# A change to a kernel

A Trainium2 kernel in Tile for eight cores. Each change is traced through the code before it is run; then its result is given, and at the end why.

## The inputs

From the reference program:

~~~python
kernel_name = 'mk_prb_d1_jaxref_r8_8ea115'
_drawn_inputs = setup_float32
def setup_float32(seed: int=0):
    np.random.seed(seed)
    _w = jnp.asarray
    def _L0_attn_setup():
        import jax, jax.numpy as jnp
        import numpy as np
        N_EMBD = 128
        N_HEAD = 16
        HEAD_DIM = N_EMBD // N_HEAD
        LATENT_DIM = N_EMBD // 2
        B, T = (4, 256)
        key = jax.random.key(0)
        ks = jax.random.split(key, 5)
        def init(k, fan_in, fan_out):
            bound = 1.0 / np.sqrt(fan_in)
            return jax.random.uniform(k, (fan_in, fan_out), jnp.float32, -bound, bound)
        return {'x': jax.random.normal(ks[0], (B, T, N_EMBD), jnp.float32), 'Wc_down': init(ks[1], N_EMBD, LATENT_DIM), 'Wq_up': init(ks[2], LATENT_DIM, N_EMBD), 'Wkv_up': init(ks[3], LATENT_DIM, 2 * HEAD_DIM), 'Wc_proj': init(ks[4], N_EMBD, N_EMBD)}
    _L0_attn_in = _L0_attn_setup()
    def _L0_ffn_setup():
        import jax, jax.numpy as jnp
        import numpy as np
        B, S, D, F, E, NS, K = (2, 128, 128, 512, 8, 8, 2)
        FS = F // NS
        key = jax.random.key(0)
        ks = jax.random.split(key, 8)
        scale = 0.02
        return {'hidden_states': jax.random.normal(ks[0], (B, S, D), jnp.float32), 'gate_W': jax.random.normal(ks[1], (E, D), jnp.float32) * scale, 'w1_e': jax.random.normal(ks[2], (E, D, F), jnp.float32) * scale, 'w3_e': jax.random.normal(ks[3], (E, D, F), jnp.float32) * scale, 'w2_e': jax.random.normal(ks[4], (E, F, D), jnp.float32) * scale, 'w1_s': jax.random.normal(ks[5], (NS, D, FS), jnp.float32) * scale, 'w3_s': jax.random.normal(ks[6], (NS, D, FS), jnp.float32) * scale, 'w2_s': jax.random.normal(ks[7], (NS, FS, D), jnp.float32) * scale}
    _L0_ffn_in = _L0_ffn_setup()
    _d = {'L0_attn_x': _L0_attn_in['x'], 'L0_attn_Wc_down': _L0_attn_in['Wc_down'], 'L0_attn_Wq_up': _L0_attn_in['Wq_up'], 'L0_attn_Wkv_up': _L0_attn_in['Wkv_up'], 'L0_attn_Wc_proj': _L0_attn_in['Wc_proj'], 'L0_ffn_gate_W': _L0_ffn_in['gate_W'], 'L0_ffn_w1_e': _L0_ffn_in['w1_e'], 'L0_ffn_w3_e': _L0_ffn_in['w3_e'], 'L0_ffn_w2_e': _L0_ffn_in['w2_e'], 'L0_ffn_w1_s': _L0_ffn_in['w1_s'], 'L0_ffn_w3_s': _L0_ffn_in['w3_s'], 'L0_ffn_w2_s': _L0_ffn_in['w2_s']}
    _x0 = _d['L0_attn_x']
    _d['L0_attn_x'] = jax.random.normal(jax.random.fold_in(jax.random.key(0), 1), (8, 512, 128), dtype=_x0.dtype)
    del _x0
    return _d
def setup_float32(seed=0):
    import zlib
    import numpy as np
    out = dict(_drawn_inputs(seed))
    spreads = {}
    factors = {'L0_attn_Wc_down': 2.803,
     'L0_attn_Wq_up': 8.0,
     'L0_attn_Wkv_up': 2.872,
     'L0_attn_Wc_proj': 2.883,
     'L0_ffn_gate_W': 8.0,
     'L0_ffn_w1_e': 8.0,
     'L0_ffn_w3_e': 8.0,
     'L0_ffn_w2_e': 8.0,
     'L0_ffn_w1_s': 8.0,
     'L0_ffn_w3_s': 8.0,
     'L0_ffn_w2_s': 8.0}
    for name, (base, spread) in spreads.items():
        noise = np.random.default_rng([zlib.crc32(name.encode()), seed]).standard_normal(out[name].shape)
        drawn = base * np.exp(spread * noise) if base else spread * noise
        out[name] = jnp.asarray(drawn.astype(out[name].dtype))
    for name, factor in factors.items():
        out[name] = (out[name] * factor).astype(out[name].dtype)
    return out
def setup_inputs():
    return {k: jnp.asarray(v).astype(jnp.bfloat16) for k, v in setup_float32(0).items()}
~~~

## The kernel

This version passes the check below.

~~~python
import numpy as np
import ml_dtypes
import concourse.bass as bass
import concourse.tile as tile
from concourse import mybir
F32 = mybir.dt.float32
BF = mybir.dt.bfloat16
ALU = mybir.AluOpType
ACTF = mybir.ActivationFunctionType
AX = mybir.AxisListType
CAP = 64
NS = 32
SHIFT = 55.0
SCALE = float(1.0 / np.sqrt(8.0))
def input_shard_spec():
    return {"L0_attn_x": (("core_a", "core_b", "hbm"), None, None)}
def _consts():
    p = np.arange(128)
    c = {}
    c["ident"] = np.eye(128)
    c["kmask"] = (p[:, None] // 8 == np.arange(16)[None, :]).astype(np.float64)
    s = np.arange(NS)
    c["cmask"] = np.where(s[None, :] > p[:, None], -1e30, 0.0)
    c["tri"] = (p[:, None] < p[None, :]).astype(np.float64)
    c["iota"] = np.tile(np.arange(1, CAP + 1), (128, 1))
    c["kone"] = np.tile(((p % 32 == 16) | (p % 32 == 17)).astype(np.float64)[None, :], (128, 1))
    names = list(c)
    offs, o = {}, 0
    for n in names:
        offs[n] = (o, c[n].shape[1])
        o += c[n].shape[1]
    b = np.concatenate([c[n] for n in names], axis=1).astype(ml_dtypes.bfloat16)
    f = np.zeros((128, 2), np.float32)
    f[:, 0] = np.where((p % 32 >= 8) & (p % 32 < 16), -1.0, 0.0)
    f[:, 1] = 1e-5
    return b, f, offs
def kernel(tc, ins, outs):
    nc = tc.nc
    x = ins["L0_attn_x"]
    wd, wq, wkv, wp = (ins["L0_attn_" + n] for n in ("Wc_down", "Wq_up", "Wkv_up", "Wc_proj"))
    gw = ins["L0_ffn_gate_W"]
    w1, w3, w2 = (ins["L0_ffn_" + n] for n in ("w1_e", "w3_e", "w2_e"))
    w1s, w3s, w2s = (ins["L0_ffn_" + n] for n in ("w1_s", "w3_s", "w2_s"))
    out = outs[0]
    cb, cf, offs = _consts()
    cb_d = nc.inline_tensor(cb, name="cb")
    cf_d = nc.inline_tensor(cf, name="cf")
    from contextlib import ExitStack
    es = ExitStack()
    with es:
        cp = es.enter_context(tc.sbuf_pool(name="cp", bufs=1))
        wk = es.enter_context(tc.sbuf_pool(name="wk", bufs=2))
        pp = es.enter_context(tc.sbuf_pool(name="pp", bufs=3))
        ps = es.enter_context(tc.psum_pool(name="ps", bufs=4))
        def m(shape=(128, 512), dt=F32):
            return ps.tile(list(shape), dt, tag="m", name="m")
        def big(shape):
            return ps.tile(list(shape), F32, tag="s2", name="s2", bufs=2)
        x_sb = cp.tile([128, 4, 128], BF, name="x_sb")
        nc.sync.dma_start(out=x_sb[:], in_=x[0].rearrange("(p i) d -> p i d", i=4))
        cbs = cp.tile([128, cb.shape[1]], BF, name="cbs")
        nc.sync.dma_start(out=cbs[:], in_=cb_d[:, :])
        wd_sb = cp.tile([128, 64], BF, name="wd_sb")
        nc.sync.dma_start(out=wd_sb[:], in_=wd[:, :])
        C = {n: cbs[:, o:o + w] for n, (o, w) in offs.items()}
        cfs = cp.tile([128, 2], F32, name="cfs")
        nc.sync.dma_start(out=cfs[:], in_=cf_d[:, :])
        wqkv = cp.tile([64, 144], BF, name="wqkv")
        nc.scalar.dma_start(out=wqkv[:, 0:128], in_=wq[:, :])
        nc.scalar.dma_start(out=wqkv[:, 128:144], in_=wkv[:, :])
        gw_sb = cp.tile([8, 128], BF, name="gw_sb")
        w1s_sb = cp.tile([128, 8, 64], BF, name="w1s_sb")
        w3s_sb = cp.tile([128, 8, 64], BF, name="w3s_sb")
        nc.sync.dma_start(out=w1s_sb[:], in_=w1s.rearrange("n d f -> d n f"))
        nc.sync.dma_start(out=w3s_sb[:], in_=w3s.rearrange("n d f -> d n f"))
        nc.sync.dma_start(out=gw_sb[:], in_=gw[:, :])
        w2s_sb = cp.tile([128, 4, 128], BF, name="w2s_sb")
        nc.sync.dma_start(out=w2s_sb[:], in_=w2s.rearrange("n f d -> (n f) d").rearrange("(p o) d -> p o d", o=4))
        wp_sb = cp.tile([128, 128], BF, name="wp_sb")
        nc.sync.dma_start(out=wp_sb[:], in_=wp[:, :])
        w1_sb = cp.tile([128, 8, 512], BF, name="w1_sb")
        w3_sb = cp.tile([128, 8, 512], BF, name="w3_sb")
        w2_sb = cp.tile([128, 8, 4, 128], BF, name="w2_sb")
        for q in range(4):
            e0, e1 = 2 * q, 2 * q + 2
            nc.sync.dma_start(out=w1_sb[:, e0:e1, :], in_=w1[e0:e1].rearrange("e d f -> d e f"))
            nc.sync.dma_start(out=w3_sb[:, e0:e1, :], in_=w3[e0:e1].rearrange("e d f -> d e f"))
        for q in range(4):
            e0, e1 = 2 * q, 2 * q + 2
            nc.sync.dma_start(out=w2_sb[:, e0:e1, :, :], in_=w2[e0:e1].rearrange("e (p o) d -> p e o d", o=4))
        eps = cp.tile([128, 1], F32, name="eps")
        nc.gpsimd.memset(eps[:], 1e-5)
        scr = cp.tile([128, 2], F32, name="scr")
        nc.vector.memset(scr[:], 1.0)
        nc.scalar.activation(out=scr[:, 0:1], in_=scr[:, 1:2], func=ACTF.Sqrt)
        dummy = cp.tile([128, 512], BF, name="dummy")
        nc.vector.memset(dummy[:], 0.0)
        ones = cp.tile([128, 128], BF, name="ones")
        nc.gpsimd.memset(ones[:], 1.0)
        one = cp.tile([1, 512], BF, name="one")
        nc.vector.memset(one[:], 1.0)
        warm = m()
        for _ in range(9):
            nc.tensor.matmul(warm[:], lhsT=dummy[:, 0:128], rhs=dummy[:], start=True, stop=True)
        negm = cp.tile([128, 4, 16, 32], BF, name="negm")
        nc.gpsimd.memset(negm[:], 0.0)
        nc.gpsimd.memset(negm[:, :, :, 17], -198.0)
        wqst = cp.tile([128, 2, 4, 4, 32], BF, name="wqst")
        nc.vector.memset(wqst[:], 0.0)
        wkst = cp.tile([128, 2, 4, 32], BF, name="wkst")
        nc.vector.memset(wkst[:], 0.0)
        kpad = cp.tile([128, 4, 512], BF, name="kpad")
        nc.gpsimd.memset(kpad[:], 0.0)
        va = cp.tile([128, 4, 9], BF, name="va")
        nc.gpsimd.memset(va[:], 1.0)
        st = cp.tile([128, 4, 6], F32, name="st")
        mv = cp.tile([128, 4, 2], F32, name="mv")
        for i in range(4):
            nc.vector.bn_stats(out=st[:, i, :], in_=x_sb[:, i, :])
        for i in range(4):
            nc.vector.bn_aggr(out=mv[:, i, :], in_=st[:, i, :])
        rstd = cp.tile([128, 4], F32, name="rstd")
        std = cp.tile([128, 4], F32, name="std")
        nc.scalar.activation(out=std[:], in_=mv[:, :, 1], func=ACTF.Sqrt, bias=eps[:], scale=1.0)
        nc.vector.reciprocal(rstd[:], std[:])
        def warmup(n, w=512):
            for _ in range(n):
                nc.tensor.matmul(warm[:, 0:w], lhsT=dummy[:, 0:128], rhs=dummy[:, 0:w], start=True, stop=True)
        def fill(n):
            f = big((128, 2, 512))[:, 0, :]
            for _ in range(n):
                nc.tensor.matmul(f, lhsT=dummy[:, 0:128], rhs=dummy[:], start=True, stop=True)
        wdT_ps = m((64, 128), BF)
        nc.tensor.transpose(wdT_ps[:], wd_sb[:], C["ident"])
        wdT = cp.tile([64, 128], BF, name="wdT")
        nc.scalar.copy(wdT[:], wdT_ps[:])
        warmup(4, 256)
        xnb = cp.tile([128, 4, 128], BF, name="xnb")
        xh = cp.tile([128, 512], BF, name="xh")
        xhp = xh[:].rearrange("c (p i) -> c i p", i=4)
        xts = []
        for ii in range(2):
            xt_ps = m((128, 2, 128), BF)
            xts.append(xt_ps)
            for i in (2 * ii, 2 * ii + 1):
                nc.vector.tensor_scalar(xnb[:, i, :], x_sb[:, i, :], mv[:, i, 0:1], rstd[:, i:i + 1], op0=ALU.subtract, op1=ALU.mult)
                nc.tensor.transpose(xt_ps[:, i % 2, :], xnb[:, i, :], C["ident"])
        warmup(2, 256)
        wf_ps = m((128, 144))
        nc.tensor.matmul(wf_ps[:], lhsT=wdT[:], rhs=wqkv[:], start=True, stop=True)
        wf = cp.tile([128, 2, 144], BF, name="wf")
        nc.scalar.copy(wf[:, 0, :], wf_ps[:])
        wkrep = cp.tile([128, 16, 8], BF, name="wkrep")
        nc.scalar.copy(wkrep[:], wf[:, 0, None, 128:136].to_broadcast([128, 16, 8]))
        for ii in range(2):
            nc.scalar.copy(xhp[:, 2 * ii:2 * ii + 2, :], xts[ii][:])
        q_ps = m()
        nc.tensor.matmul(q_ps[:], lhsT=wf[:, 0, 0:128], rhs=xh[:], start=True, stop=True)
        kr_ps = m((128, NS))
        nc.tensor.matmul(kr_ps[:], lhsT=wkrep[:].rearrange("l h d -> l (h d)"), rhs=xh[:, 0:NS], start=True, stop=True)
        qt = cp.tile([128, 512], BF, name="qt")
        nc.scalar.copy(qt[:], q_ps[:])
        kbd = cp.tile([128, 16, NS], BF, name="kbd")
        nc.vector.tensor_tensor(kbd[:], C["kmask"][:, :, None].to_broadcast([128, 16, NS]),
                                kr_ps[:, None, :].to_broadcast([128, 16, NS]), op=ALU.mult)
        qa = cp.tile([128, 4, 512], BF, name="qa")
        kk = cp.tile([128, 512], BF, name="kk")
        nc.vector.tensor_tensor(wf[:, 1, :], wf_ps[:], wf[:, 0, :], op=ALU.subtract)
        for z in range(2):
            for r in range(2):
                nc.vector.tensor_copy(wkst[:, z, :, 8 * r:8 * r + 8], wf[:, z, None, 128:136].to_broadcast([128, 4, 8]))
                nc.gpsimd.tensor_copy(wqst[:, z, :, :, 8 * r:8 * r + 8], wf[:, z, 0:128].rearrange("l (g j d) -> l g j d", g=4, j=4))
        warmup(3)
        def sample(g):
            sm = m((128, 4, 4, NS))
            for i in range(4):
                nc.tensor.matmul(sm[:, i, :, :], lhsT=qt[:, i * 128:(i + 1) * 128], rhs=kbd[:, 4 * g:4 * g + 4, :], start=True, stop=(i > 0))
                if i == 0:
                    nc.tensor.matmul(sm[:, 0, :, :], lhsT=C["ident"], rhs=C["cmask"][:, None, :].to_broadcast([128, 4, NS]), start=False, stop=True)
            nc.vector.tensor_reduce(out=negm[:, :, 4 * g:4 * g + 4, 16], in_=sm[:], axis=AX.X, op=ALU.max, negate=True)
        def stack(g):
            qg = m()
            for z in range(2):
                nc.tensor.matmul(qg[:], lhsT=wqst[:, z, g, :, :].rearrange("l j c -> l (j c)"), rhs=xh[:], start=(z == 0), stop=False)
            for i in range(4):
                nc.tensor.matmul(qg[:, i * 128:(i + 1) * 128], lhsT=negm[:, i, 4 * g:4 * g + 4, :].rearrange("p j c -> p (j c)"),
                                 rhs=C["ident"], start=False, stop=(i == 3))
            (nc.scalar.copy if g == 0 else nc.vector.tensor_copy)(qa[:, g, :], qg[:])
        sample(0)
        k_ps = big((128, 2, 512))[:, 0, :]
        for z in range(2):
            nc.tensor.matmul(k_ps, lhsT=wkst[:, z, :, :].rearrange("l j c -> l (j c)"), rhs=xh[:], start=(z == 0), stop=False)
        nc.tensor.matmul(k_ps, lhsT=C["kone"][0:1, :], rhs=one[:], start=False, stop=True)
        kh = cp.tile([128, 512], BF, name="kh")
        nc.scalar.copy(kh[:], k_ps)
        nc.scalar.activation(out=scr[:, 0:1], in_=kh[:, 0:1], func=ACTF.Exp)
        warmup(2)
        stack(0)
        nc.vector.scalar_tensor_tensor(kk[:], kh[:], cfs[:, 0:1], k_ps, op0=ALU.mult, op1=ALU.add)
        for j in range(4):
            r = slice(32 * j, 32 * j + 32)
            nc.vector.tensor_copy(kpad[r, j, :], kk[r, :])
        hs = cp.tile([128, 4, 512], BF, name="hs")
        w1f = w1s_sb[:].rearrange("d n f -> d (n f)").rearrange("d (p o) -> d p o", o=4)
        w3f = w3s_sb[:].rearrange("d n f -> d (n f)").rearrange("d (p o) -> d p o", o=4)
        def shared():
            for o in range(4):
                gp, up_ = m(), m()
                nc.tensor.matmul(gp[:], lhsT=w1f[:, :, o], rhs=xh[:], start=True, stop=True)
                nc.tensor.matmul(up_[:], lhsT=w3f[:, :, o], rhs=xh[:], start=True, stop=True)
                th = wk.tile([128, 512], BF, tag="sg", name="sg", bufs=3)
                nc.scalar.activation(out=th[:], in_=gp[:], func=ACTF.Tanh, scale=0.5)
                t = wk.tile([128, 512], BF, tag="st", name="st")
                nc.vector.scalar_tensor_tensor(t[:], th[:], 1.0, gp[:], op0=ALU.add, op1=ALU.mult)
                nc.vector.scalar_tensor_tensor(hs[:, o, :], t[:], 0.03125, up_[:], op0=ALU.mult, op1=ALU.mult)
                yield
        yt = cp.tile([128, 4, 128], BF, name="yt")
        rla = cp.tile([128, 4, 4, 4], F32, name="rla")
        probs = {}
        def scores(g):
            pa, pb = [], []
            probs[g] = (pa, pb, [])
            def score(dst, j, b, t0):
                n = dst.shape[-1]
                nc.tensor.matmul(dst, lhsT=kpad[:, j, b * 128:(b + 1) * 128], rhs=qa[:, g, t0:t0 + n], start=True, stop=True)
            for jp in range(2):
                for kind in range(2):
                    s2 = big((128, 2, 512))
                    for jj in range(2):
                        j = 2 * jp + jj
                        if kind == 0:
                            score(s2[:, jj, :], j, 0, 0)
                        else:
                            score(s2[:, jj, 0:384], j, 1, 128)
                            score(s2[:, jj, 384:512], j, 3, 384)
                    p = pp.tile([128, 2, 512], BF, tag="pa%d" % kind, name="p", bufs=6)
                    nc.scalar.activation(out=p[:], in_=s2[:], func=ACTF.Exp, scale=SCALE)
                    for a in ((0,) if kind == 0 else (0, 384)):
                        nc.gpsimd.affine_select(out=p[:, :, a:a + 128], in_=p[:, :, a:a + 128], compare_op=ALU.is_ge, fill=0.0, base=0,
                                                pattern=[[0, 2], [1, 128]], channel_multiplier=-1)
                    (pa if kind == 0 else pb).append(p)
                    yield
            s2 = big((128, 4, 256))
            for j in range(4):
                score(s2[:, j, :], j, 2, 256)
            pc = pp.tile([128, 4, 256], BF, tag="pc", name="pc", bufs=3)
            nc.scalar.activation(out=pc[:], in_=s2[:], func=ACTF.Exp, scale=SCALE)
            nc.gpsimd.affine_select(out=pc[:, :, 0:128], in_=pc[:, :, 0:128], compare_op=ALU.is_ge, fill=0.0, base=0,
                                    pattern=[[0, 4], [1, 128]], channel_multiplier=-1)
            probs[g][2].append(pc)
            yield
        def attend(g):
            pa, pb, pcs = probs.pop(g)
            y = m((128, 4, 4, 9))
            for j in range(4):
                A, B = pa[j // 2][:, j % 2, :], pb[j // 2][:, j % 2, :]
                for i in range(4):
                    for b in range(i + 1):
                        if b == 0:
                            w = A[:, i * 128:(i + 1) * 128]
                        elif b == 1:
                            w = B[:, (i - 1) * 128:i * 128]
                        elif b == 2:
                            w = pcs[0][:, j, (i - 2) * 128:(i - 1) * 128]
                        else:
                            w = B[:, 384:512]
                        nc.tensor.matmul(y[:, i, j, :], lhsT=w, rhs=va[:, b, :], start=(b == 0), stop=(b == i))
                yield
            rl = rla[:, g, :, :]
            nc.vector.reciprocal(rl, y[:, :, :, 8])
            flg = fl[:, 16 * g:16 * g + 16].rearrange("p (i j) -> p i j", i=4)
            nc.vector.tensor_scalar(flg, rl, 1e34, None, op0=ALU.is_gt)
            nc.vector.scalar_tensor_tensor(flg, rl, 1e-36, flg, op0=ALU.is_lt, op1=ALU.add)
            yield
            nc.vector.tensor_tensor(yt[:, :, 32 * g:32 * g + 32].rearrange("p i (j d) -> p i j d", j=4), y[:, :, :, 0:8],
                                    rla[:, g, :, :, None].to_broadcast([128, 4, 4, 8]), op=ALU.mult)
        h = cp.tile([128, 8, 2, 4, 128], BF, name="h")
        obs = cp.tile([128, 4, 4, 128], BF, name="obs")
        w1v = w1_sb[:].rearrange("d e (p o) -> d e p o", o=4)
        w3v = w3_sb[:].rearrange("d e (p o) -> d e p o", o=4)
        fl = cp.tile([128, 96], BF, name="fl")
        fli = cp.tile([1, 1], mybir.dt.int32, name="fli")
        def unit(e, hf, silu, tag="m"):
            rhs = xg[:, e, 2 * hf:2 * hf + 2, :].rearrange("p i c -> p (i c)")
            if tag == "s":
                gu = big((128, 2, 4, 128))
                gu = (gu[:, 0, :, :], gu[:, 1, :, :])
            else:
                gu = (m((128, 4, 128))[:], m((128, 4, 128))[:])
            for k, w in enumerate((w1v, w3v)):
                for o in range(4):
                    nc.tensor.matmul(gu[k][:, o, :], lhsT=w[:, e, :, o], rhs=rhs, start=True, stop=True)
            sg = wk.tile([128, 4, 128], BF, tag="sg", name="sg", bufs=3)
            hd = h[:, e, hf, :, :]
            nc.scalar.activation(out=sg[:], in_=gu[0], func=ACTF.Silu if silu else ACTF.Tanh, scale=1.0 if silu else 0.5)
            yield
            if silu:
                nc.vector.scalar_tensor_tensor(hd, sg[:], 2.0, gu[1], op0=ALU.mult, op1=ALU.mult)
            else:
                t = wk.tile([128, 4, 128], BF, tag="st", name="st")
                nc.vector.scalar_tensor_tensor(t[:], sg[:], 1.0, gu[0], op0=ALU.add, op1=ALU.mult)
                yield
                nc.vector.tensor_tensor(hd, t[:], gu[1], op=ALU.mult)
        def split(n):
            e = n - 4
            w = (w1f, w3f) if n < 4 else (w1v, w3v)
            def mm(k):
                b = m()
                if n < 4:
                    nc.tensor.matmul(b[:], lhsT=w[k][:, :, n], rhs=xh[:], start=True, stop=True)
                else:
                    for o in range(4):
                        nc.tensor.matmul(b[:, o * 128:(o + 1) * 128], lhsT=w[k][:, e, :, o], rhs=xg[:, e, 0:2, :].rearrange("p i c -> p (i c)"), start=True, stop=True)
                return b
            g = mm(0)
            th = wk.tile([128, 512], BF, tag="sg", name="sg", bufs=3)
            nc.scalar.activation(out=th[:], in_=g[:], func=ACTF.Tanh, scale=0.5)
            yield
            u = mm(1)
            t = wk.tile([128, 512], BF, tag="st", name="st")
            nc.vector.scalar_tensor_tensor(t[:], th[:], 1.0, g[:], op0=ALU.add, op1=ALU.mult)
            yield
            if n < 4:
                nc.vector.scalar_tensor_tensor(hs[:, n, :], t[:], 0.03125, u[:], op0=ALU.mult, op1=ALU.mult)
            else:
                nc.vector.tensor_tensor(h[:, e, 0, :, :], t[:].rearrange("p (o c) -> p o c", o=4), u[:].rearrange("p (o c) -> p o c", o=4), op=ALU.mult)
        def down(hf, q0, q1):
            o_ps = m((128, 2, 2, 128))
            for q in range(q0, q1):
                for i in range(2):
                    for o in range(4):
                        for z in range(2):
                            e = 2 * q + z
                            nc.tensor.matmul(o_ps[64 * z:64 * z + 64, q - q0, i, :], lhsT=h[:, e, hf, o, 64 * i:64 * i + 64], rhs=w2_sb[:, e, o, :], start=(o == 0), stop=(o == 3))
            i0 = 2 * hf
            nc.vector.tensor_tensor(obs[:, q0:q1, i0:i0 + 2, :], o_ps[:, 0:q1 - q0, :, :], gsl[:, q0:q1, i0:i0 + 2, None].to_broadcast([128, q1 - q0, 2, 128]), op=ALU.mult)
        def mix(*its):
            its = list(its)
            while its:
                its = [it for it in its if next(it, "end") != "end"]
        from itertools import chain
        gates = cp.tile([128, 4, 8], BF, name="gates")
        disp = cp.tile([128, 4, 8, CAP], BF, name="disp")
        xg = cp.tile([128, 8, 4, CAP], BF, name="xg")
        cmb = cp.tile([128, 4, 4, 128], BF, name="cmb")
        pos = cp.tile([128, 4, 8], BF, name="pos")
        def route():
            xrT_ps = m((128, 512), BF)
            for i in range(4):
                nc.tensor.transpose(xrT_ps[:, i * 128:(i + 1) * 128], x_sb[:, i, :], C["ident"])
            xrT = cp.tile([128, 512], BF, name="xrT")
            nc.vector.tensor_copy(xrT[:], xrT_ps[:])
            gt_ps = m((128, 8), BF)
            nc.tensor.transpose(gt_ps[:], gw_sb[:], C["ident"][0:8, 0:8])
            gwt = cp.tile([128, 8], BF, name="gwt")
            nc.vector.tensor_copy(gwt[:], gt_ps[:])
            lg_ps = m((128, 5, 8))
            for i in range(4):
                nc.tensor.matmul(lg_ps[:, i, :], lhsT=xrT[:, i * 128:(i + 1) * 128], rhs=gwt[:], start=True, stop=True)
            nc.tensor.matmul(lg_ps[:, 4, :], lhsT=ones[:], rhs=gwt[:], start=True, stop=True)
            gs = cp.tile([128, 4, 8], F32, name="gs")
            nc.vector.tensor_tensor(gs[:], mv[:, :, 0:1].to_broadcast([128, 4, 8]), lg_ps[:, None, 4, :].to_broadcast([128, 4, 8]), op=ALU.mult)
            lg = cp.tile([128, 4, 8], F32, name="lg")
            nc.vector.tensor_tensor(lg[:], lg_ps[:, 0:4, :], gs[:], op=ALU.subtract)
            nc.vector.tensor_tensor(lg[:], lg[:], rstd[:, :, None].to_broadcast([128, 4, 8]), op=ALU.mult)
            top = cp.tile([128, 4, 8], F32, name="top")
            for i in range(4):
                nc.vector.max(out=top[:, i, :], in_=lg[:, i, :])
            sel = cp.tile([128, 4, 8], BF, name="sel")
            nc.vector.tensor_tensor(sel[:], lg[:], top[:, :, 1:2].to_broadcast([128, 4, 8]), op=ALU.is_ge)
            pos_ps = m((128, 4, 8))
            nc.tensor.matmul(pos_ps[:].rearrange("p i e -> p (i e)"), lhsT=C["tri"], rhs=sel[:].rearrange("p i e -> p (i e)"), start=True, stop=True)
            nc.vector.scalar_tensor_tensor(pos[:], pos_ps[:], 1.0, sel[:], op0=ALU.add, op1=ALU.mult)
            ex = cp.tile([128, 4, 8], F32, name="ex")
            nc.vector.tensor_tensor(ex[:], lg[:], top[:, :, 0:1].to_broadcast([128, 4, 8]), op=ALU.subtract)
            nc.scalar.activation(out=ex[:], in_=ex[:], func=ACTF.Exp)
            sume = cp.tile([128, 4], F32, name="sume")
            nc.vector.tensor_reduce(out=sume[:], in_=ex[:], axis=AX.X, op=ALU.add)
            nc.vector.reciprocal(sume[:], sume[:])
            nc.vector.scalar_tensor_tensor(ex[:], ex[:], 0.25, sel[:], op0=ALU.mult, op1=ALU.mult)
            nc.vector.tensor_tensor(gates[:], ex[:], sume[:, :, None].to_broadcast([128, 4, 8]), op=ALU.mult)
        def values():
            v_ps = m((128, 4, 8))
            for i in range(4):
                for z in range(2):
                    nc.tensor.matmul(v_ps[:, i, :], lhsT=xh[:, i * 128:(i + 1) * 128], rhs=wf[:, z, 136:144], start=(z == 0), stop=(z == 1))
            nc.vector.tensor_copy(va[:, :, 0:8], v_ps[:])
        def gather(i):
            nc.vector.tensor_tensor(disp[:, i, :, :], C["iota"][:, None, :].to_broadcast([128, 8, CAP]),
                                    pos[:, i, :, None].to_broadcast([128, 8, CAP]), op=ALU.is_equal)
            xg_ps = m()
            nc.tensor.matmul(xg_ps[:], lhsT=xnb[:, i, :], rhs=disp[:, i, :, :].rearrange("p e c -> p (e c)"), start=True, stop=True)
            nc.vector.tensor_copy(xg[:, :, i, :], xg_ps[:].rearrange("p (e c) -> p e c", e=8))
        gsl = cp.tile([128, 4, 4], F32, name="gsl")
        def slots():
            gs_ps = m((128, 4, 4, 2))
            for i in range(4):
                ct = m((128, 4, 128), BF)
                for q in range(4):
                    d = disp[:, i, 2 * q:2 * q + 2, :].rearrange("p e c -> p (e c)")
                    nc.tensor.transpose(ct[:, q, :], d, C["ident"])
                    nc.tensor.matmul(gs_ps[:, q, i, :], lhsT=d, rhs=gates[:, i, 2 * q:2 * q + 2], start=True, stop=True)
                nc.vector.tensor_copy(cmb[:, i, :, :], ct[:])
                yield
            for z in range(2):
                nc.vector.tensor_copy(gsl[64 * z:64 * z + 64, :, :], gs_ps[64 * z:64 * z + 64, :, :, z])
        s0, s1 = scores(0), scores(1)
        next(s0)
        next(s0)
        route()
        next(s0)
        next(s0)
        sample(1)
        stack(1)
        next(s0)
        next(s1)
        sample(2)
        stack(2)
        next(s1)
        values()
        next(s1)
        sample(3)
        stack(3)
        next(s1)
        gather(0)
        next(s1)
        gather(1)
        nc.vector.tensor_scalar(fl[:, 64:96], pos[:].rearrange("p i e -> p (i e)"), CAP + 0.5, None, op0=ALU.is_gt)
        def end(it):
            for _ in it:
                pass
        misc = {0: lambda: end(attend(0)), 1: lambda: gather(2), 2: lambda: gather(3), 3: lambda: end(attend(1)),
                6: lambda: end(attend(2))}
        sl = slots()
        sc = chain(scores(2), scores(3))
        prev = iter(())
        for k in range(10):
            next(sc)
            end(prev)
            if k in misc:
                misc[k]()
            if k in (4, 5):
                next(sl)
                next(sl)
            if k == 6:
                end(sl)
            if k < 6:
                prev = split(k)
                next(prev)
        es.enter_context(tc.manual_schedule(engines={mybir.EngineType.PE, mybir.EngineType.Activation, mybir.EngineType.DVE}))
        prev = split(6)
        next(prev)
        at = attend(3)
        for _ in range(4):
            next(at)
        next(at)
        next(prev)
        last = split(7)
        next(last)
        fill(1)
        f_ps = big((1, 2, 512))[:, 0, 0:96]
        nc.tensor.matmul(f_ps, lhsT=ones[:, 0:1], rhs=fl[:], start=True, stop=True)
        nc.vector.tensor_reduce(out=fli[:], in_=f_ps, axis=AX.X, op=ALU.max)
        fill(2)
        end(prev)
        end(at)
        end(last)
        bad = nc.values_load(fli[0:1, 0:1], min_val=0, max_val=256)
        with tc.If(bad > 0, preferred_fallthrough_block=False):
            cm = cp.tile([128, 896], BF, name="cm")
            nc.gpsimd.memset(cm[:], 0.0)
            nc.gpsimd.affine_select(out=cm[:], in_=cm[:], compare_op=ALU.is_ge, fill=-1e30, base=384, pattern=[[-1, 896]], channel_multiplier=1)
            kt_ps = m((8, 512))
            for z in range(2):
                nc.tensor.matmul(kt_ps[:], lhsT=wf[:, z, 128:136], rhs=xh[:], start=(z == 0), stop=(z == 1))
            kt = cp.tile([8, 2, 512], BF, name="kt")
            nc.vector.tensor_copy(kt[:, 0, :], kt_ps[:])
            nc.vector.tensor_tensor(kt[:, 1, :], kt_ps[:], kt[:, 0, :], op=ALU.subtract)
            with tc.For_i(0, 16, 1) as hh:
                with tc.For_i(0, 4, 1) as ii:
                    qh_ps = m((8, 128))
                    for z in range(2):
                        nc.tensor.matmul(qh_ps[:], lhsT=wf[:, z, bass.ds(hh * 8, 8)], rhs=xh[:, bass.ds(ii * 128, 128)], start=(z == 0), stop=(z == 1))
                    qh = wk.tile([8, 2, 128], BF, tag="qh", name="qh")
                    nc.vector.tensor_copy(qh[:, 0, :], qh_ps[:])
                    nc.vector.tensor_tensor(qh[:, 1, :], qh_ps[:], qh[:, 0, :], op=ALU.subtract)
                    sc = m()
                    for n, (zq, zk) in enumerate(((0, 0), (0, 1), (1, 0))):
                        nc.tensor.matmul(sc[:], lhsT=qh[:, zq, :], rhs=kt[:, zk, :], start=(n == 0), stop=False)
                    nc.tensor.matmul(sc[:], lhsT=C["ident"], rhs=cm[:, bass.ds(384 - ii * 128, 512)], start=False, stop=True)
                    mx = wk.tile([128, 2], F32, tag="mx", name="mx")
                    nc.vector.tensor_reduce(out=mx[:, 0:1], in_=sc[:], axis=AX.X, op=ALU.max)
                    nc.vector.tensor_scalar(mx[:, 1:2], mx[:, 0:1], -SCALE, None, op0=ALU.mult)
                    pr_ = wk.tile([128, 512], BF, tag="pr", name="pr")
                    nc.scalar.activation(out=pr_[:], in_=sc[:], func=ACTF.Exp, scale=SCALE, bias=mx[:, 1:2])
                    pt_ps = m((128, 512), BF)
                    for b in range(4):
                        nc.tensor.transpose(pt_ps[:, b * 128:(b + 1) * 128], pr_[:, b * 128:(b + 1) * 128], C["ident"])
                    pt = wk.tile([128, 512], BF, tag="pt", name="pt")
                    nc.vector.tensor_copy(pt[:], pt_ps[:])
                    ys = m((128, 9))
                    for b in range(4):
                        nc.tensor.matmul(ys[:], lhsT=pt[:, b * 128:(b + 1) * 128], rhs=va[:, b, :], start=(b == 0), stop=(b == 3))
                    nc.vector.reciprocal(mx[:, 0:1], ys[:, 8:9])
                    nc.vector.tensor_tensor(yt[:, bass.ds(ii, 1), bass.ds(hh * 8, 8)].rearrange("p x d -> p (x d)"), ys[:, 0:8], mx[:, 0:1].to_broadcast([128, 8]), op=ALU.mult)
            rt = cp.tile([128, 4, 128], F32, name="rt")
            nc.vector.memset(rt[:], 0.0)
            with tc.For_i(0, 8, 1) as ee:
                hx = wk.tile([128, 4, 512], BF, tag="hx", name="hx", bufs=1)
                with tc.For_i(0, 4, 1) as oo:
                    gx, ux = m(), m()
                    nc.tensor.matmul(gx[:], lhsT=w1v[:, bass.ds(ee, 1), :, bass.ds(oo, 1)].rearrange("d x p y -> d (x p y)"), rhs=xh[:], start=True, stop=True)
                    nc.tensor.matmul(ux[:], lhsT=w3v[:, bass.ds(ee, 1), :, bass.ds(oo, 1)].rearrange("d x p y -> d (x p y)"), rhs=xh[:], start=True, stop=True)
                    sx = wk.tile([128, 512], BF, tag="sg", name="sg", bufs=3)
                    nc.scalar.activation(out=sx[:], in_=gx[:], func=ACTF.Silu)
                    nc.vector.scalar_tensor_tensor(hx[:, bass.ds(oo, 1), :].rearrange("f x t -> f (x t)"), sx[:], 2.0, ux[:], op0=ALU.mult, op1=ALU.mult)
                hxv = hx[:].rearrange("f o (p i) -> f o p i", i=4)
                with tc.For_i(0, 4, 1) as ii:
                    ox = m((128, 1, 128))
                    for o in range(4):
                        nc.tensor.matmul(ox[:, 0, :], lhsT=hxv[:, o, :, bass.ds(ii, 1)].rearrange("f p x -> f (p x)"), rhs=w2_sb[:, bass.ds(ee, 1), o, :].rearrange("f x d -> f (x d)"), start=(o == 0), stop=(o == 3))
                    tx = wk.tile([128, 1, 128], F32, tag="tx", name="tx", bufs=1)
                    nc.vector.tensor_tensor(tx[:], ox[:], gates[:, bass.ds(ii, 1), bass.ds(ee, 1)].to_broadcast([128, 1, 128]), op=ALU.mult)
                    nc.vector.tensor_tensor(rt[:, bass.ds(ii, 1), :], rt[:, bass.ds(ii, 1), :], tx[:], op=ALU.add)
            nc.vector.tensor_tensor(x_sb[:], x_sb[:], rt[:], op=ALU.add)
            nc.vector.memset(cmb[:], 0.0)
        yT = cp.tile([128, 512], BF, name="yT")
        def turn():
            yT_ps = m((128, 512), BF)
            for i in range(4):
                nc.tensor.transpose(yT_ps[:, i * 128:(i + 1) * 128], yt[:, i, :], C["ident"])
            nc.vector.tensor_copy(yT[:], yT_ps[:])
        yTv = yT[:].rearrange("c (p i) -> c p i", i=4)
        hsv = hs[:].rearrange("f o (p i) -> f o p i", i=4)
        mine = [cp.tile([128, 2, 128], BF, name="mine%d" % z) for z in range(2)]
        every = [cp.tile([128, 8, 256], BF, name="every%d" % z) for z in range(2)]
        outv = out.rearrange("r (p i) d -> p r i d", i=4)
        fins = {}
        def base(z):
            fin = fins[z] = m((128, 2, 128))
            for i in (2 * z, 2 * z + 1):
                f = fin[:, i % 2, :]
                nc.tensor.matmul(f, lhsT=C["ident"], rhs=x_sb[:, i, :], start=(i % 2 == 0), stop=False)
                for o in range(4):
                    nc.tensor.matmul(f, lhsT=hsv[:, o, :, i], rhs=w2s_sb[:, o, :], start=False, stop=False)
                nc.tensor.matmul(f, lhsT=yTv[:, :, i], rhs=wp_sb[:], start=False, stop=False)
        def combine(z, qs):
            for q in qs:
                for i in (2 * z, 2 * z + 1):
                    nc.tensor.matmul(fins[z][:, i % 2, :], lhsT=cmb[:, i, q, :], rhs=obs[:, q, i, :], start=False, stop=(i % 2 == 1 and q == 3))
        def send(z):
            nc.scalar.copy(mine[z][:], fins[z][:])
            for p0, k in (((0, 0),) if z == 0 else ((0, 1), (64, 2))):
                pr_ = slice(p0, 128 if z == 0 else p0 + 64)
                cc.remote_dma_broadcast_einops(every[z][pr_], mine[z][pr_].rearrange("p i d -> p (i d)"), remote_sem=cc.sems[k], repeat="R p f -> S p R f")
        with tc.collective(replica_groups=[list(range(8))], shared_outs=[e[:] for e in every], sems=3) as cc:
            end(unit(4, 0, True, "s"))
            end(unit(5, 0, True, "s"))
            turn()
            end(unit(6, 0, True, "m"))
            down(0, 0, 2)
            end(unit(7, 0, True, "s"))
            end(unit(0, 1, True, "s"))
            end(unit(1, 1, True, "m"))
            down(0, 2, 4)
            end(unit(2, 1, True, "s"))
            base(0)
            end(unit(3, 1, True, "s"))
            combine(0, range(4))
            send(0)
            end(unit(4, 1, True, "s"))
            end(unit(5, 1, True, "m"))
            down(1, 0, 2)
            end(unit(6, 1, True, "s"))
            end(unit(7, 1, True, "s"))
            down(1, 2, 3)
            base(1)
            combine(1, (0, 1, 2))
            down(1, 3, 4)
            combine(1, (3,))
            send(1)
            cc.wait_inc(cc.sems[0], 16, acquire=[every[0][:]])
            cc.wait_inc(cc.sems[1], 16, acquire=[every[1][0:64]])
            cc.wait_inc(cc.sems[2], 16, acquire=[every[1][64:128]])
        nc.sync.dma_start(out=outv[:, :, 0:2, :], in_=every[0][:].rearrange("p r (i d) -> p r i d", i=2))
        nc.sync.dma_start(out=outv[0:64, :, 2:4, :], in_=every[1][0:64].rearrange("p r (i d) -> p r i d", i=2))
        nc.scalar.dma_start(out=outv[64:128, :, 2:4, :], in_=every[1][64:128].rearrange("p r (i d) -> p r i d", i=2))
~~~

## The check

Each version is built for the chip and then run in the instruction-level simulator with its race detector on. The run must end, and the outputs must be finite and agree with the reference within bounds. A version can fail by a data race, a semaphore race, a deadlock, NaN or inf, wrong values, a read of memory that it has not written, or a refusal by the build. The simulator fills memory that was never written with NaN and refuses most reads of bytes that still belong to an earlier tile. Tile gives a tile its slot at its first write; tiles of one tag take their slots in the order in which the code first writes them, while other ready work may be reordered; a deadlock over slots is found when the kernel is built. The race detector takes semaphore waits and drains, with what follows from them, as order. Queue order serves between TensorE's matmuls and transposes, except in the row-tile case below; on another engine it does not order a compute instruction's write after an earlier compute instruction's read, whatever the distance. It also counts as data races, when nothing orders them, two engines on one PSUM bank and 32-partition quadrant, reads included; two matmuls from different row tiles of one tiling mode into one bank and quadrant; and two Pool instructions in which different Q7 cores both read or both write the same 16 partitions, the cores being counted from each operand's start partition. A wait on an engine's compute instruction covers its earlier compute instructions. Most reads of SBUF or PSUM bytes last written under another tensor's name are refused, padding included.

## Change 1, to the kernel above

~~~diff
--- before.py
+++ after.py
@@ -54,8 +54,8 @@
         ps = es.enter_context(tc.psum_pool(name="ps", bufs=4))
         def m(shape=(128, 512), dt=F32):
             return ps.tile(list(shape), dt, tag="m", name="m")
-        def big(shape):
-            return ps.tile(list(shape), F32, tag="s2", name="s2", bufs=2)
+        def big(shape, dt=F32):
+            return ps.tile(list(shape), dt, tag="s2", name="s2", bufs=2)
         x_sb = cp.tile([128, 4, 128], BF, name="x_sb")
         nc.sync.dma_start(out=x_sb[:], in_=x[0].rearrange("(p i) d -> p i d", i=4))
         cbs = cp.tile([128, cb.shape[1]], BF, name="cbs")
@@ -429,6 +429,14 @@
         def end(it):
             for _ in it:
                 pass
+        fins = {}
+        hsv = hs[:].rearrange("f o (p i) -> f o p i", i=4)
+        def start(z):
+            fins[z] = m((128, 2, 128))
+            for i in (2 * z, 2 * z + 1):
+                for o in range(4):
+                    nc.tensor.matmul(fins[z][:, i % 2, :], lhsT=hsv[:, o, :, i], rhs=w2s_sb[:, o, :], start=(i % 2 == 0 and o == 0), stop=False)
+                yield
         misc = {0: lambda: end(attend(0)), 1: lambda: gather(2), 2: lambda: gather(3), 3: lambda: end(attend(1)),
                 6: lambda: end(attend(2))}
         sl = slots()
@@ -457,11 +465,12 @@
         next(prev)
         last = split(7)
         next(last)
-        fill(1)
+        s0 = start(0)
+        next(s0)
         f_ps = big((1, 2, 512))[:, 0, 0:96]
         nc.tensor.matmul(f_ps, lhsT=ones[:, 0:1], rhs=fl[:], start=True, stop=True)
         nc.vector.tensor_reduce(out=fli[:], in_=f_ps, axis=AX.X, op=ALU.max)
-        fill(2)
+        end(s0)
         end(prev)
         end(at)
         end(last)
@@ -470,7 +479,7 @@
             cm = cp.tile([128, 896], BF, name="cm")
             nc.gpsimd.memset(cm[:], 0.0)
             nc.gpsimd.affine_select(out=cm[:], in_=cm[:], compare_op=ALU.is_ge, fill=-1e30, base=384, pattern=[[-1, 896]], channel_multiplier=1)
-            kt_ps = m((8, 512))
+            kt_ps = big((8, 512))
             for z in range(2):
                 nc.tensor.matmul(kt_ps[:], lhsT=wf[:, z, 128:136], rhs=xh[:], start=(z == 0), stop=(z == 1))
             kt = cp.tile([8, 2, 512], BF, name="kt")
@@ -484,7 +493,7 @@
                     qh = wk.tile([8, 2, 128], BF, tag="qh", name="qh")
                     nc.vector.tensor_copy(qh[:, 0, :], qh_ps[:])
                     nc.vector.tensor_tensor(qh[:, 1, :], qh_ps[:], qh[:, 0, :], op=ALU.subtract)
-                    sc = m()
+                    sc = big((128, 512))
                     for n, (zq, zk) in enumerate(((0, 0), (0, 1), (1, 0))):
                         nc.tensor.matmul(sc[:], lhsT=qh[:, zq, :], rhs=kt[:, zk, :], start=(n == 0), stop=False)
                     nc.tensor.matmul(sc[:], lhsT=C["ident"], rhs=cm[:, bass.ds(384 - ii * 128, 512)], start=False, stop=True)
@@ -493,7 +502,7 @@
                     nc.vector.tensor_scalar(mx[:, 1:2], mx[:, 0:1], -SCALE, None, op0=ALU.mult)
                     pr_ = wk.tile([128, 512], BF, tag="pr", name="pr")
                     nc.scalar.activation(out=pr_[:], in_=sc[:], func=ACTF.Exp, scale=SCALE, bias=mx[:, 1:2])
-                    pt_ps = m((128, 512), BF)
+                    pt_ps = big((128, 512), BF)
                     for b in range(4):
                         nc.tensor.transpose(pt_ps[:, b * 128:(b + 1) * 128], pr_[:, b * 128:(b + 1) * 128], C["ident"])
                     pt = wk.tile([128, 512], BF, tag="pt", name="pt")
@@ -508,7 +517,7 @@
             with tc.For_i(0, 8, 1) as ee:
                 hx = wk.tile([128, 4, 512], BF, tag="hx", name="hx", bufs=1)
                 with tc.For_i(0, 4, 1) as oo:
-                    gx, ux = m(), m()
+                    gx, ux = big((128, 512)), big((128, 512))
                     nc.tensor.matmul(gx[:], lhsT=w1v[:, bass.ds(ee, 1), :, bass.ds(oo, 1)].rearrange("d x p y -> d (x p y)"), rhs=xh[:], start=True, stop=True)
                     nc.tensor.matmul(ux[:], lhsT=w3v[:, bass.ds(ee, 1), :, bass.ds(oo, 1)].rearrange("d x p y -> d (x p y)"), rhs=xh[:], start=True, stop=True)
                     sx = wk.tile([128, 512], BF, tag="sg", name="sg", bufs=3)
@@ -516,7 +525,7 @@
                     nc.vector.scalar_tensor_tensor(hx[:, bass.ds(oo, 1), :].rearrange("f x t -> f (x t)"), sx[:], 2.0, ux[:], op0=ALU.mult, op1=ALU.mult)
                 hxv = hx[:].rearrange("f o (p i) -> f o p i", i=4)
                 with tc.For_i(0, 4, 1) as ii:
-                    ox = m((128, 1, 128))
+                    ox = big((128, 1, 128))
                     for o in range(4):
                         nc.tensor.matmul(ox[:, 0, :], lhsT=hxv[:, o, :, bass.ds(ii, 1)].rearrange("f p x -> f (p x)"), rhs=w2_sb[:, bass.ds(ee, 1), o, :].rearrange("f x d -> f (x d)"), start=(o == 0), stop=(o == 3))
                     tx = wk.tile([128, 1, 128], F32, tag="tx", name="tx", bufs=1)
@@ -531,18 +540,13 @@
                 nc.tensor.transpose(yT_ps[:, i * 128:(i + 1) * 128], yt[:, i, :], C["ident"])
             nc.vector.tensor_copy(yT[:], yT_ps[:])
         yTv = yT[:].rearrange("c (p i) -> c p i", i=4)
-        hsv = hs[:].rearrange("f o (p i) -> f o p i", i=4)
         mine = [cp.tile([128, 2, 128], BF, name="mine%d" % z) for z in range(2)]
         every = [cp.tile([128, 8, 256], BF, name="every%d" % z) for z in range(2)]
         outv = out.rearrange("r (p i) d -> p r i d", i=4)
-        fins = {}
         def base(z):
-            fin = fins[z] = m((128, 2, 128))
             for i in (2 * z, 2 * z + 1):
-                f = fin[:, i % 2, :]
-                nc.tensor.matmul(f, lhsT=C["ident"], rhs=x_sb[:, i, :], start=(i % 2 == 0), stop=False)
-                for o in range(4):
-                    nc.tensor.matmul(f, lhsT=hsv[:, o, :, i], rhs=w2s_sb[:, o, :], start=False, stop=False)
+                f = fins[z][:, i % 2, :]
+                nc.tensor.matmul(f, lhsT=C["ident"], rhs=x_sb[:, i, :], start=False, stop=False)
                 nc.tensor.matmul(f, lhsT=yTv[:, :, i], rhs=wp_sb[:], start=False, stop=False)
         def combine(z, qs):
             for q in qs:
@@ -557,27 +561,29 @@
             end(unit(4, 0, True, "s"))
             end(unit(5, 0, True, "s"))
             turn()
+            base(0)
             end(unit(6, 0, True, "m"))
             down(0, 0, 2)
             end(unit(7, 0, True, "s"))
             end(unit(0, 1, True, "s"))
+            combine(0, (0, 1))
             end(unit(1, 1, True, "m"))
             down(0, 2, 4)
             end(unit(2, 1, True, "s"))
-            base(0)
             end(unit(3, 1, True, "s"))
-            combine(0, range(4))
+            combine(0, (2, 3))
             send(0)
-            end(unit(4, 1, True, "s"))
-            end(unit(5, 1, True, "m"))
+            end(unit(4, 1, True, "m"))
+            end(unit(5, 1, True, "s"))
             down(1, 0, 2)
             end(unit(6, 1, True, "s"))
-            end(unit(7, 1, True, "s"))
+            end(start(1))
+            base(1)
+            end(unit(7, 1, True, "m"))
+            combine(1, (0, 1))
             down(1, 2, 3)
-            base(1)
-            combine(1, (0, 1, 2))
             down(1, 3, 4)
-            combine(1, (3,))
+            combine(1, (2, 3))
             send(1)
             cc.wait_inc(cc.sems[0], 16, acquire=[every[0][:]])
             cc.wait_inc(cc.sems[1], 16, acquire=[every[1][0:64]])
~~~

### Trace

1. The diff, hunk by hunk.
 - `big` takes a dtype; tag "s2", 2 slots of two banks each.
 - `fins`, `hsv` and a generator `start(z)` appear before the `misc` table. `start` takes one "m" tile (128,2,128) fp32, 1 KiB, and opens it with the shared-expert matmuls.
 - `fill(1)` and `fill(2)` go; `s0 = start(0)`, `next(s0)` and `end(s0)` take their places.
 - In the `If`: `kt_ps`, `sc`, `pt_ps`, `gx`, `ux`, `ox` move from "m" to "s2"; `qh_ps` and `ys` stay on "m".
 - `base` loses its tile and shared matmuls; its first matmul has `start=False`.
 - The tail is reordered: `base(0)` after `turn()`, split `combine`, some `unit` tags swapped between "s" and "m", `start(1)` late.

2. PSUM space: "m" is 4 slots of one bank, "s2" is 2 slots of two banks, 8 banks in all. A bf16 (128,512) tile is 1 KiB, and `gx` and `ux` are 2 KiB each, so no slot grows.

3. Name shadowing. `s0` was the `scores(0)` generator, already drained of the items used; `s0 = start(0)` rebinds it. Was s0's last `next` before? Five `next(s0)` calls precede. `sc` inside the `If` was already rebound. `start` as a function against the keyword `start=` in matmul: no clash. `hs` is defined above, so `hsv` resolves; `w2s_sb` too.

4. When is `hs` written relative to `start(0)`? `split(n)` for n<4 writes `hs[:, n, :]` in its last segment. Loop k=0..9: `prev = split(k)` for k<6, ended at k+1. So `hs` 0..3 are written by k=4. `start(0)` is traced after, and reads are ordered as RAW. `hs` shape is (128,4,512), `hsv[:, o, :, i]` is 128 columns with step 4, as before.

5. Slot order under `manual_schedule`, for PE, Activation and DVE. Does the "m" order deadlock? First writes in trace order: `split(6)` g6; `attend(3)` y; `next(prev)` on 6 writes u6; `last=split(7)` writes g7. `next(at)` four times gives the four `j` yields; the fifth gives reciprocal and flags. `start(0)` is then the next "m" tile, fins0.
 With 4 slots: g6, y, u6, g7 are live when `next(s0)` writes fins0. The slot it needs is g6's. g6's readers are the Tanh and the scalar_tensor_tensor with `g[:]`. `next(prev)` emits the segment from the first yield: u=mm(1), then t's STT reading g, then yield. So g6's last reader is issued before fins0's first write, and g6 can release.

6. The next "m" writes: `end(s0)` adds nothing; `end(prev)` reads u6; `end(at)` reads y; `end(last)` first resumes with `u = mm(1)` for 7, a new tile. It needs a slot: live are y, u6, g7, fins0; oldest is y. Its last readers are the DVE multiply from `end(at)`, and u6's is in `end(prev)`, both traced earlier than `end(last)`. In DVE program order: t6, rl, flags, reduce fli, h6, yt multiply, then t7. PE's u7 waits on DVE's u6/y read, which does not wait on PE u7. The PE queue before it holds fins0 matmuls and the f_ps matmul; f_ps depends on `fl`, written by the DVE before the reduce. No cycle.

7. `fill` took "s2" slots: `fill(1)` and `fill(2)` each made one. Their removal leaves f_ps alone, whose slot was held by earlier score tiles, read by ScalarE Exp before. `warm` was first written long ago and its tag is "m"; last written by `warmup(3)` or `warmup(2)`, so it frees. Closed.

8. Inside the `If`, fins0 stays live on "m" across the branch: 3 slots left. Loop tiles on "m" are `qh_ps` and `ys` only. "s2": `kt_ps`, then per trip `sc` and `pt_ps`, 2 slots. `kt_ps` is read before the loops. `sc` is last read by Exp, `pt_ps` by the copy. Later `gx`, `ux` fill both slots; gx is released by Silu and ux by STT. `ox` takes one slot per trip. All fit.
 `pt_ps` is bf16, and `nc.tensor.transpose` of bf16 input writes an input-dtype output, legal.
 On the fallback path the branch also alters `x_sb` and zeroes `cmb`; `base` reads `x_sb` and `combine` reads `cmb`, both after the branch. fins0 before the branch holds only `hs` times `w2s`, which the branch does not touch. Values hold on either path.

9. Accumulation bits of fins0. `start` sets the flag at i=2z, o=0 only; it clears the whole bank × four quadrants, writes columns 0..127. For i=2z+1, `start=False` meets clear bits on columns 128..255 and overwrites. `base` adds with `start=False`, `combine` adds and ends with `stop` at odd i and q=3. Is any other group opened in fins0's bank meanwhile? Each "m" tile is a whole bank, so a `start=True` elsewhere cannot clear these bits. The sum equals the earlier one: shared, x, projection, experts.
 The stop flag: for i even there is no stop at all, as in the old `combine`. The Trainium skill states `last_mm` has no effect on the bits.

10. "m" in the tail, 4 slots, with fins0 pinned from before `If` until `send(0)`. First: h for e=0..3 hf 0 come from `split(4..7)`. Trace: `unit(4)`, `unit(5)` on "s"; `turn` yT_ps on "m", read by DVE copy. `base(0)` adds into fins0, waits on yT. `unit(6,0,"m")` takes two "m": live fins0, yT_ps, gu0, gu1 = 4; earlier u7 and g7 are read. `down(0,0,2)` takes one, yT_ps's slot, free. `unit(1,1,"m")` takes two: live fins0, o_ps, two gu: 4, older ones read by then. `down(0,2,4)` one. `combine(0,(2,3))`, `send(0)` frees fins0.
 `unit(4,1,"m")` two, `down(1,0,2)` one, `start(1)` one: live at most fins1, o_ps and the two; `unit(7,1,"m")` two: fins1, o_ps(1,0,2), two gu = 4. `down(1,2,3)` takes one, releasing o_ps(1,0,2), read by its DVE multiply already traced; `down(1,3,4)` takes a gu slot, read by Silu and STT within `end(unit(7))`. None waits on a later instruction in the queue.

11. Do slots rotate strictly? If allocation were round robin by age, the pinned fins0 would block the fourth allocation after it. The Tile page describes slot allocation from a free pool, and `warm`-like long-lived tiles already show out-of-turn release: here `y` of `attend(3)` outlives none of note, but old `fin1` was taken before `down(1,3,4)` and read only at `send(1)`, with one tile between. That does not decide it. Freedom from the pool, as described, closes it; the residual is that a release covers any free slot.

12. Data order for `combine(0,(0,1))`: `obs[:, 0:2, 0:2]` is written by `down(0,0,2)`, traced before. `(2,3)` follows `down(0,2,4)`. `combine(1,(0,1))` follows `down(1,0,2)`; `(2,3)` follows both later downs. `down(0,0,2)` uses experts 0..3; h for those hf 0 come from splits 4..7. `down(0,2,4)` needs 4..7 hf 0: units 4, 5, 6, 7 are traced before. `down(1,0,2)` needs 0..3 hf 1: units 0..3 traced. `down(1,2,3)` needs 4, 5; `down(1,3,4)` needs 6, 7: traced.

13. Bank sharing of engines: while PE accumulates fins0, no other engine reads it until `send(0)`. `down` writes row tile 0 in both column halves, K=128, unchanged. `start` uses K=128 everywhere, so no row-tile clash.
 Crossing the `If`: PSUM is open over a branch, and the loop back-edges reset semaphores; tracked dependencies on fins0 are PE to PE.

14. Forecast: every read has a prior writer, sums agree, slots fit. The riskiest access is the `start=False` matmul of `base(0)` into fins0, opened before the branch; the bank held whole by fins0 and `start=(i % 2 == 0 and o == 0)` close it. The remaining doubt is slot order around the pinned tile. A pass is expected.

Verdict before the run: it passes the check (chance of passing: 77 in 100).

### Result

The version passed the check.

## Why change 1 passed

A near version deadlocked:

~~~text
concourse.bass_interp.DeadlockException: Deadlock detected!
Tile m_899 (needed by I-893, BassTileConditionalBlock from kernel.py::478) is waiting for a slot of tag 'm' (without tag= or offset=, a tile's tag is its name) of pool 'ps' (bufs=4); only 1 of that tag's slots is held (by m_857), but this control-flow block can't start until as many are free as its body uses.
If the tiles on a line above must be live at the same time, raise bufs= for their tag or give some of them another tag.
Core 0, ins I-1024, InstMatmult from kernel.py::292 deadlocked waiting for instruction I-893, BassTileConditionalBlock from kernel.py::478 to start in instruction I-1024
[cut]
~~~

From that version to this one:

~~~diff
--- before.py
+++ after.py
@@ -55,6 +55,6 @@
         def m(shape=(128, 512), dt=F32):
             return ps.tile(list(shape), dt, tag="m", name="m")
-        def big(shape):
-            return ps.tile(list(shape), F32, tag="s2", name="s2", bufs=2)
+        def big(shape, dt=F32):
+            return ps.tile(list(shape), dt, tag="s2", name="s2", bufs=2)
         x_sb = cp.tile([128, 4, 128], BF, name="x_sb")
         nc.sync.dma_start(out=x_sb[:], in_=x[0].rearrange("(p i) d -> p i d", i=4))
@@ -480,5 +480,5 @@
             nc.gpsimd.memset(cm[:], 0.0)
             nc.gpsimd.affine_select(out=cm[:], in_=cm[:], compare_op=ALU.is_ge, fill=-1e30, base=384, pattern=[[-1, 896]], channel_multiplier=1)
-            kt_ps = m((8, 512))
+            kt_ps = big((8, 512))
             for z in range(2):
                 nc.tensor.matmul(kt_ps[:], lhsT=wf[:, z, 128:136], rhs=xh[:], start=(z == 0), stop=(z == 1))
@@ -494,5 +494,5 @@
                     nc.vector.tensor_copy(qh[:, 0, :], qh_ps[:])
                     nc.vector.tensor_tensor(qh[:, 1, :], qh_ps[:], qh[:, 0, :], op=ALU.subtract)
-                    sc = m()
+                    sc = big((128, 512))
                     for n, (zq, zk) in enumerate(((0, 0), (0, 1), (1, 0))):
                         nc.tensor.matmul(sc[:], lhsT=qh[:, zq, :], rhs=kt[:, zk, :], start=(n == 0), stop=False)
@@ -503,5 +503,5 @@
                     pr_ = wk.tile([128, 512], BF, tag="pr", name="pr")
                     nc.scalar.activation(out=pr_[:], in_=sc[:], func=ACTF.Exp, scale=SCALE, bias=mx[:, 1:2])
-                    pt_ps = m((128, 512), BF)
+                    pt_ps = big((128, 512), BF)
                     for b in range(4):
                         nc.tensor.transpose(pt_ps[:, b * 128:(b + 1) * 128], pr_[:, b * 128:(b + 1) * 128], C["ident"])
@@ -518,5 +518,5 @@
                 hx = wk.tile([128, 4, 512], BF, tag="hx", name="hx", bufs=1)
                 with tc.For_i(0, 4, 1) as oo:
-                    gx, ux = m(), m()
+                    gx, ux = big((128, 512)), big((128, 512))
                     nc.tensor.matmul(gx[:], lhsT=w1v[:, bass.ds(ee, 1), :, bass.ds(oo, 1)].rearrange("d x p y -> d (x p y)"), rhs=xh[:], start=True, stop=True)
                     nc.tensor.matmul(ux[:], lhsT=w3v[:, bass.ds(ee, 1), :, bass.ds(oo, 1)].rearrange("d x p y -> d (x p y)"), rhs=xh[:], start=True, stop=True)
@@ -526,5 +526,5 @@
                 hxv = hx[:].rearrange("f o (p i) -> f o p i", i=4)
                 with tc.For_i(0, 4, 1) as ii:
-                    ox = m((128, 1, 128))
+                    ox = big((128, 1, 128))
                     for o in range(4):
                         nc.tensor.matmul(ox[:, 0, :], lhsT=hxv[:, o, :, bass.ds(ii, 1)].rearrange("f p x -> f (p x)"), rhs=w2_sb[:, bass.ds(ee, 1), o, :].rearrange("f x d -> f (x d)"), start=(o == 0), stop=(o == 3))
~~~

The place most at risk was the branch `with tc.If(bad > 0, ...)`. `start(0)` writes `fins[0]` before it, and only `send(0)`, after it, reads that tile for the last time, so one of the four "m" slots stays held across the block. The deciding rule comes from the message: a control-flow block "can't start until as many are free as its body uses".

In the near version `kt_ps`, `qh_ps`, `sc`, `pt_ps`, `ys`, `gx`, `ux` and `ox` were all on "m", eight tiles over four slots. The message reports one held, by m_857; three were free and the block still could not start, so it asked for all four. The held tile is `fins[0]`, since no other "m" tile written before the block is used after it. The block waited for that slot, its release stood behind the block, and the build found the cycle; there was no program.

This version sends six of those tiles to `big`, tag "s2". Only `qh_ps` and `ys` remain on "m", at most two slots with three free. On "s2" the last tile before the block is `f_ps`, whose reader `tensor_reduce` feeds `fli` and thus `bad`, so both slots can be free. In the kernel before change 1, `base(0)` first wrote `fins[0]` after the branch, so nothing in `fins` was held across it.

On a chip. No chip run of this version is shown, and a pass in the simulator leaves that open.

The trace in hindsight. The forecast was right. Step 8 decided it: "3 slots left" and only `qh_ps` and `ys` on "m"; it counted per-tile reuse and did not know that the whole block waits for its slots at the start. Step 6 is false: "t6, rl, flags" should be rl, flags, t6, since the fifth `next(at)` precedes `next(prev)`; its conclusion stands. No step rested on left-out lines. The pass settles step 11's doubt about rotation around the held tile as far as this build goes.

To carry over. When a change keeps a tile live across an `If` block, count the slots of its tag that the block's body uses for tiles first written in it against those left free, because the block starts only when as many are free.
